# A change to a kernel

A Trainium2 kernel in Tile. Each change is traced through the code before it is run; then its result is given, and at the end why.

## The inputs

The reference program's inputs, by name, type and shape:

~~~text
x: float32 [1, 384, 384, 128]
L0_conv_norm_g: float32 [128]
L0_conv_norm_b: float32 [128]
L0_conv_Wa: float32 [128, 128]
L0_conv_ba: float32 [128]
L0_conv_Wb: float32 [128, 128]
L0_conv_bb: float32 [128]
L0_conv_Wga: float32 [128, 128]
L0_conv_bga: float32 [128]
L0_conv_Wgb: float32 [128, 128]
L0_conv_bgb: float32 [128]
L0_conv_Wo: float32 [128, 128]
L0_conv_bo: float32 [128]
L0_conv_Wgo: float32 [128, 128]
L0_conv_bgo: float32 [128]
L0_conv_normo_g: float32 [128]
L0_conv_normo_b: float32 [128]
L1_conv_W_left: float32 [128, 128]
L1_conv_b_left: float32 [128]
L1_conv_W_right: float32 [128, 128]
L1_conv_b_right: float32 [128]
L1_conv_W_gate: float32 [128, 128]
L1_conv_b_gate: float32 [128]
L1_conv_W_eq: float32 [128, 128]
L1_conv_b_eq: float32 [128]
L1_conv_W_out: float32 [128, 128]
L1_conv_b_out: float32 [128]
L1_conv_ln_scale: float32 [128]
L1_conv_ln_bias: float32 [128]
~~~

## The kernel

This version passes the check below.

~~~python
from contextlib import ExitStack
import concourse.bass as bass
import concourse.tile as tile
from concourse import mybir
from concourse.masks import make_identity
from concourse._compat import with_exitstack
FP = mybir.dt.float32
AF = mybir.ActivationFunctionType
ALU = mybir.AluOpType
AX = mybir.AxisListType
PSUM = bass.MemoryType.PSUM
DRAM = bass.MemoryType.DRAM
EPS = 1e-5
@with_exitstack
def kernel_body(ctx: ExitStack, tc: tile.TileContext, ins, out: bass.AP):
    nc = tc.nc
    ctx.enter_context(tc.manual_schedule())
    P = 128
    x = ins["x"][0]
    N, C = x.shape[1], x.shape[2]
    NB = N // P
    y_out = out[0]
    const = ctx.enter_context(tc.tile_pool(name="const", bufs=1))
    dram = ctx.enter_context(tc.tile_pool(name="dram", bufs=1, space=DRAM))
    A = dram.tile([P, N, N], FP, tag="A", name="A")
    B = dram.tile([P, N, N], FP, tag="B", name="B")
    G = dram.tile([N, N, C], FP, tag="G", name="G")
    Z = dram.tile([N, N, C], FP, tag="Z", name="Z")
    X = [dram.tile([P, P, N], FP, tag=f"X{q}", name=f"X{q}") for q in range(NB)]
    def ctile(shape, name):
        return const.tile(shape, FP, tag=name, name=name)
    ident = ctile([P, P], "ident")
    make_identity(nc, ident)
    center = ctile([P, P], "center")
    mhalf = ctile([P, 16], "mhalf")
    nc.gpsimd.memset(mhalf, -0.5)
    def column(name, q=None):
        t = ctile([P, 1], "c_" + name)
        (q or nc.sync).dma_start(out=t, in_=ins[name].rearrange("(c o) -> c o", o=1))
        return t
    def rows(name, q=None):
        t = ctile([P, C], "r_" + name)
        (q or nc.sync).dma_start(out=t, in_=ins[name].partition_broadcast(P))
        return t
    def matrix(name):
        t = ctile([P, P], "m_" + name)
        nc.sync.dma_start(out=t, in_=ins[name])
        return t
    L0, L1 = "L0_conv_", "L1_conv_"
    wT, bcol = {}, {}
    w_o0 = ctile([P, P], "w_o0")
    nb_w, ob_w = ctile([P, P], "nb_w"), ctile([P, P], "ob_w")
    def over(t, n):
        return t[:, None, :].to_broadcast([P, n, C])
    CG, CX, CT, BR = 64, 16, 4, 32
    TS = CX // CT
    NT = NB * (N // CX)
    with tc.tile_pool(name="wprep", bufs=6) as wp, tc.tile_pool(name="p1x", bufs=4) as px, tc.tile_pool(name="p1s", bufs=3) as ps, tc.tile_pool(
        name="p1o", bufs=2
    ) as po, tc.tile_pool(name="p1t", bufs=2, space=PSUM) as ppt, tc.tile_pool(
        name="p1p", bufs=6, space=PSUM
    ) as ppp:
        tiles, turned, bts, gated, b_out_of = {}, {}, {}, {}, []
        def place(n):
            rb, c = divmod(n, N // CX)
            return rb * P, c * CX
        def fetch(n, parts=1):
            if n >= NT:
                return
            r0, c0 = place(n)
            xt = px.tile([P, CX, C], FP, tag="xt", name=f"xt_{n}")
            for k in range(0, CX, CX // parts):
                nc.sync.dma_start(
                    out=xt[:, k : k + CX // parts, :], in_=x[r0 : r0 + P, c0 + k : c0 + k + CX // parts, :]
                )
            tiles[n] = {
                "x": xt,
                "st": ps.tile([P, CX, 6], FP, tag="st", name=f"st_{n}"),
                "mv": ps.tile([P, CX, 2], FP, tag="mv", name=f"mv_{n}"),
                "rstd": ps.tile([P, CX], FP, tag="rstd", name=f"rstd_{n}"),
                "off": ps.tile([P, CX], FP, tag="off", name=f"off_{n}"),
            }
        def statistics(n, t):
            if n >= NT:
                return
            for c in range(t * CT, (t + 1) * CT):
                nc.vector.bn_stats(tiles[n]["st"][:, c, :], tiles[n]["x"][:, c, :])
                nc.vector.bn_aggr(tiles[n]["mv"][:, c, :], tiles[n]["st"][:, c, :])
        def norm_factors(n, c0=0, c1=CX):
            if n >= NT:
                return
            mv, rstd, off = (tiles[n][k][:, c0:c1] for k in ("mv", "rstd", "off"))
            nc.gpsimd.tensor_scalar(rstd, mv[:, :, 1], EPS, None, ALU.add)
            nc.gpsimd.tensor_tensor(rstd, rstd, mhalf[:, 0 : c1 - c0], ALU.pow)
            nc.gpsimd.tensor_tensor(off, mv[:, :, 0], rstd, ALU.mult)
            nc.gpsimd.tensor_scalar(off, off, -1.0, None, ALU.mult)
            if c0 == 0:
                tiles[n]["zn"] = px.tile([P, CX, C], FP, tag="zn", name=f"zn_{n}", bufs=2)
        def normalise(n, t, cs=range(CT)):
            if n >= NT:
                return
            g = tiles[n]
            for c in (t * CT + k for k in cs):
                nc.scalar.activation(
                    g["zn"][:, c, :], g["x"][:, c, :], AF.Identity,
                    bias=g["off"][:, c : c + 1], scale=g["rstd"][:, c : c + 1],
                )
        def residual(n):
            if n >= NT:
                return
            r0, c0 = place(n)
            zb = po.tile([P, CX, C], FP, tag="zb", name=f"zb_{n}")
            nc.gpsimd.tensor_tensor(zb, tiles[n]["x"], over(b_out, CX), ALU.add)
            nc.gpsimd.dma_start(out=Z[r0 : r0 + P, c0 : c0 + CX, :], in_=zb)
        def turn(s):
            n, t = divmod(s, TS)
            if n >= NT:
                return
            ptr = ppt.tile([P, CT, P], FP, tag="ptr", name=f"ptr_{s}")
            for c in range(CT):
                nc.tensor.transpose(ptr[:, c, :], tiles[n]["zn"][:, t * CT + c, :], ident)
            turned[s] = ptr
        def turned_out(s):
            if s // TS >= NT:
                return
            zT = ps.tile([P, CT, P], FP, tag="zT", name=f"zT_{s}")
            nc.scalar.copy(zT, turned[s])
            turned[s] = zT
        def gate(s):
            n, t = divmod(s, TS)
            gs = gated.pop(s)
            gt = tiles[n]["gt"]
            nc.scalar.activation(gt[:, t * CT : (t + 1) * CT, :], gs, AF.Sigmoid)
            if t == TS - 1:
                r0, c0 = place(n)
                nc.gpsimd.dma_start(out=G[r0 : r0 + P, c0 : c0 + CX, :], in_=gt)
                tiles.pop(n - 1, None)
        def step(s):
            n, t = divmod(s, TS)
            r0, c0 = place(n)
            if t == 0:
                fetch(n + 3)
                if n:
                    norm_factors(n + 1)
                tiles[n]["at"] = po.tile([P, CX, P], FP, tag="at", name=f"at_{n}")
                tiles[n]["gt"] = po.tile([P, CX, C], FP, tag="gt", name=f"gt_{n}")
                if c0 % CG == 0:
                    bts[n // (CG // CX)] = po.tile([P, P, CG], FP, tag="bt", name=f"bt_{n}")
            at, bt = tiles[n]["at"], bts[n // (CG // CX)]
            k0 = c0 % CG + t * CT
            zT = turned.pop(s)
            ahead = (n + 1, t - 1) if t else (n, TS - 1)
            def proj(k):
                pk = ppp.tile([P, CT, P], FP, tag="pk", name=f"p{k}_{s}")
                nc.tensor.matmul(pk, lhsT=wT[k], rhs=zT, start=True, stop=True)
                return pk
            def sigmoid(k, pg):
                sg = ps.tile([P, CT, P], FP, tag="sg", name=f"sg{k}_{s}")
                nc.scalar.activation(sg, pg, AF.Sigmoid, bias=bcol["g" + k])
                return sg
            if n == 0:
                statistics(1, t)
                norm_factors(1, t * CT, t * CT + CT)
            statistics(n + 2, t)
            pga, pa = proj("ga"), proj("a")
            sga = sigmoid("a", pga)
            if s:
                gate(s - 1)
            normalise(*ahead, range(CT // 2))
            nc.vector.scalar_tensor_tensor(
                at[:, t * CT : (t + 1) * CT, :], pa, bcol["a"], sga, ALU.add, ALU.mult
            )
            if t == TS - 1:
                nc.gpsimd.dma_start(out=A[:, c0 : c0 + CX, r0 : r0 + P], in_=at)
            pgb = proj("gb")
            sgb = sigmoid("b", pgb)
            turn(s + 1)
            turned_out(s + 1)
            normalise(*ahead, range(CT // 2, CT))
            pb = proj("b")
            nc.vector.scalar_tensor_tensor(
                bt[:, :, k0 : k0 + CT].rearrange("d r c -> d c r"), pb, bcol["b"], sgb, ALU.add, ALU.mult
            )
            pgo = ppp.tile([P, CT, C], FP, tag="pk", name=f"pgo_{s}")
            for c in range(CT):
                nc.tensor.matmul(pgo[:, c, :], lhsT=zT[:, c, :], rhs=wT["go"], start=True, stop=True)
            gs = ps.tile([P, CT, C], FP, tag="gs", name=f"gs_{s}")
            nc.vector.tensor_tensor(gs, pgo, over(gate_bias, CT), ALU.add)
            gated[s] = gs
            if n == 1 and t < 3:
                residual(t)
            if n > 1 and t == 1:
                residual(n + 1)
            if k0 + CT == CG:
                b_out_of.extend((bt, r0, c0 + CX - CG, k) for k in range(0, P, BR))
            if t == TS - 1:
                store_b(len(b_out_of) if n == NT - 1 else 1)
        def store_b(pieces):
            for bt, r0, k0, r in b_out_of[:pieces]:
                nc.sync.dma_start(out=B[:, r0 + r : r0 + r + BR, k0 : k0 + CG], in_=bt[:, r : r + BR, :])
            del b_out_of[:pieces]
        def weight(k, q):
            w = wp.tile([P, P], FP, tag="w", name="w_" + k)
            q.dma_start(out=w, in_=ins[L0 + "W" + k])
            wT[k] = w
        def prepare(k):
            both = ppp.tile([P, CT, P], FP, tag="pk", name="w_" + k)
            pt, pb = both[:, 0, :], both[:, 1, :]
            nc.tensor.transpose(pt, wT[k], ident)
            raw = wp.tile([P, P], FP, tag="raw", name="raw_" + k, bufs=2)
            nc.vector.tensor_copy(raw, pt)
            scaled = ctile([P, P], "wT_" + k)
            nc.vector.tensor_scalar(scaled, raw, og if k == "o" else ng, None, ALU.mult)
            if k in ("go", "o"):
                bias = o_bias if k == "o" else gate_bias
                nc.tensor.matmul(pb, lhsT=ob_w if k == "o" else nb_w, rhs=raw, start=True, stop=True)
                nc.vector.tensor_tensor(bias, pb, bias, ALU.add)
            else:
                nc.tensor.matmul(pb[:, 0:1], lhsT=raw, rhs=nb, start=True, stop=True)
                nc.vector.tensor_tensor(bcol[k], pb[:, 0:1], bcol[k], ALU.add)
            wT[k] = scaled
        fetch(0, TS)
        for k in ("ga", "a", "gb", "b", "go"):
            weight(k, nc.scalar)
        ng, nb = column(L0 + "norm_g"), column(L0 + "norm_b")
        for k in ("ga", "a", "gb", "b"):
            bcol[k] = column(L0 + "b" + k)
        fetch(1)
        gate_bias = rows(L0 + "bgo")
        fetch(2)
        b_out, b_off = rows(L1 + "b_out"), column(L1 + "b_out")
        og, ob, o_bias = column(L0 + "normo_g"), column(L0 + "normo_b"), rows(L0 + "bo")
        weight("o", nc.sync)
        w_left, w_eq, w_right, w_gate, w_out = (
            matrix(L1 + k) for k in ("W_left", "W_eq", "W_right", "W_gate", "W_out")
        )
        b_left, b_eq, b_right, b_gate = (column(L1 + k) for k in ("b_left", "b_eq", "b_right", "b_gate"))
        ln_s, ln_b = rows(L1 + "ln_scale"), rows(L1 + "ln_bias")
        prepare("ga")
        prepare("a")
        for t in range(TS):
            statistics(0, t)
            norm_factors(0, t * CT, t * CT + CT)
            if t < TS - 1:
                normalise(0, t)
            if t == 0:
                turn(0)
                turned_out(0)
                prepare("gb")
                prepare("b")
                nc.vector.tensor_copy(nb_w, nb.to_broadcast([P, P]))
            if t == 1:
                prepare("go")
        for s in range(NT * TS):
            step(s)
            if s == TS:
                nc.vector.tensor_copy(ob_w, ob.to_broadcast([P, P]))
                prepare("o")
                nc.vector.tensor_scalar(center, ident, -1.0 / C, None, ALU.add)
                pc = ppp.tile([P, CT, P], FP, tag="pk", name="pc")[:, 0, :]
                nc.tensor.matmul(pc, lhsT=center, rhs=wT["o"], start=True, stop=True)
                nc.vector.tensor_copy(w_o0, pc)
                nc.vector.tensor_copy(w_o0[0:1, :], o_bias[0:1, :])
                nc.vector.tensor_tensor(w_left, w_left, w_eq, ALU.add)
                nc.vector.tensor_tensor(b_left, b_left, b_eq, ALU.add)
                nc.vector.tensor_scalar(b_right, b_right, float(N), None, ALU.mult)
                nc.vector.tensor_scalar(b_off, b_off, -1.0, None, ALU.mult)
        gate(NT * TS - 1)
    def by_third(t):
        return t.rearrange("i (q p) -> i q p", q=NB)
    sums = ctx.enter_context(tc.tile_pool(name="sums", bufs=1, reuse_waits="tile"))
    x0, s1, s2, rs0 = (sums.tile([P, NB, N], FP, tag=k, name=k) for k in ("x0", "s1", "s2", "rs0"))
    nc.gpsimd.memset(s1, 0.0)
    nc.gpsimd.memset(s2, 0.0)
    LAST, AHEAD, R = 8, 6, 4
    pl = ctx.enter_context(tc.tile_pool(name="p3l", bufs=3, reuse_waits="tile"))
    group = {}
    def load(u):
        if u % R:
            return
        xr = pl.tile([P, R, N], FP, tag="xr", name=f"xr_{u}")
        zr = pl.tile([P, R, NB, C], FP, tag="zr", name=f"zr_{u}")
        gr = pl.tile([P, R, NB, C], FP, tag="gr", name=f"gr_{u}")
        u1 = u % P
        nc.sync.dma_start(out=xr, in_=X[u // P][:, u1 : u1 + R, :])
        nc.sync.dma_start(out=gr, in_=G[u : u + R].rearrange("i (p q) c -> p i q c", q=NB))
        nc.sync.dma_start(out=zr, in_=Z[u : u + R].rearrange("i (p q) c -> p i q c", q=NB))
        g = {"x": xr, "z": zr, "g": gr}
        g["total"] = pl.tile([P, R], FP, tag="total", name=f"total_{u}", bufs=4)
        g["right"] = pl.tile([P, R], FP, tag="right", name=f"right_{u}", bufs=4)
        group[u // R] = g
    def deviation(ib, bank):
        def work(k):
            return sums.tile([P, N], FP, tag="w" + k, name=f"{k}_{ib}")
        v, t, r, sg, sd = (work(k) for k in ("v", "t", "r", "sg", "sd"))
        nc.scalar.activation(t, s1[:, ib, :], AF.Square, scale=1.0 / C)
        yield
        nc.vector.scalar_tensor_tensor(v, s2[:, ib, :], 1.0 / C, t, ALU.mult, ALU.subtract)
        nc.vector.tensor_scalar(v, v, 0.0, EPS, ALU.max, ALU.add)
        nc.scalar.activation(sg, v, AF.Sqrt)
        yield
        nc.vector.reciprocal(r, sg)
        yield
        nc.scalar.activation(t, r, AF.Square)
        nc.vector.scalar_tensor_tensor(t, t, -0.5, v, ALU.mult, ALU.mult)
        yield
        nc.vector.scalar_tensor_tensor(r, t, 1.5, r, ALU.add, ALU.mult)
        yield
        nc.vector.tensor_tensor(sd, v, r, ALU.mult)
        nc.sync.dma_start(out=X[ib][0], in_=sd)
        yield
        yield
        pr = bank(ib)
        for q in range(NB):
            nc.tensor.transpose(pr[:, q * P : (q + 1) * P], r[:, q * P : (q + 1) * P], ident)
        nc.scalar.copy(rs0[:, :, ib * P : (ib + 1) * P], pr.rearrange("p (q i) -> p q i", q=NB))
    def advance(g, n=1):
        for _ in range(n):
            next(g, None)
    with tc.tile_pool(name="p2", bufs=LAST, reuse_waits="tile") as p2, tc.tile_pool(
        name="p2s", bufs=12, reuse_waits="tile"
    ) as p2s, tc.tile_pool(name="p2p", bufs=5, space=PSUM, reuse_waits="tile") as pp2, tc.tile_pool(
        name="p2q", bufs=2, space=PSUM, reuse_waits="tile"
    ) as pq2, tc.tile_pool(name="p2t", bufs=1, space=PSUM, reuse_waits="tile") as pt2:
        factors, squares = {}, []
        def fetch(d):
            if d >= C:
                return
            ad = p2.tile([P, NB, N], FP, tag="ad", name=f"ad_{d}")
            bd = p2.tile([P, NB, N], FP, tag="bd", name=f"bd_{d}")
            nc.sync.dma_start(out=ad, in_=A[d].rearrange("(q p) i -> p q i", p=P))
            nc.sync.dma_start(out=bd, in_=B[d].rearrange("(q p) k -> p q k", p=P))
            factors[d] = ad, bd
        def add_squares():
            while squares:
                sq, ib = squares.pop()
                nc.vector.tensor_tensor(s2[:, ib, :], sq, s2[:, ib, :], ALU.add)
        def product(d, ib):
            ad, bd = factors[d]
            pm = pp2.tile([P, N], FP, tag="pm", name=f"pm_{d}_{ib}")
            for q in range(NB):
                nc.tensor.matmul(
                    pm, lhsT=ad[:, q, ib * P : (ib + 1) * P], rhs=bd[:, q, :],
                    start=(q == 0), stop=(q == NB - 1),
                )
            if d == 0:
                nc.scalar.copy(by_third(x0[:, ib, :]), pm.rearrange("i (p q) -> i q p", q=NB))
                return
            xd = p2s.tile([P, N], FP, tag="xd", name=f"xd_{d}_{ib}")
            nc.vector.tensor_tensor(
                by_third(xd), pm.rearrange("i (p q) -> i q p", q=NB), by_third(x0[:, ib, :]), ALU.subtract
            )
            add_squares()
            sq = pq2.tile([P, N], FP, tag="sq", name=f"sq_{d}_{ib}")
            nc.scalar.activation(sq, xd, AF.Square)
            squares.append((sq, ib))
            nc.gpsimd.tensor_tensor(s1[:, ib, :], s1[:, ib, :], xd, ALU.add)
            nc.sync.dma_start(out=X[ib][d], in_=xd)
        for d in range(AHEAD):
            fetch(d)
        for d in range(C - LAST):
            fetch(d + AHEAD)
            for ib in range(NB):
                product(d, ib)
        for d in range(C - LAST + AHEAD, C):
            fetch(d)
        behind = None
        for ib in range(NB):
            if ib == NB - 1:
                load(0)
                load(R)
            for d in range(C - LAST, C):
                product(d, ib)
                if behind:
                    advance(behind)
            add_squares()
            behind = deviation(
                ib, lambda b: pt2.tile([P, N], FP, tag="pr", name=f"pr_{b}")
                if b < NB - 1 else pp.tile([P, N], FP, tag="ptr", name="pr_last")
            )
        advance(behind, 2)
    with tc.tile_pool(name="p3s", bufs=4, reuse_waits="tile") as ps, tc.tile_pool(
        name="p3g", bufs=4, reuse_waits="tile"
    ) as pg3, tc.tile_pool(name="p3y", bufs=2, space=PSUM, reuse_waits="tile") as pyp, tc.tile_pool(
        name="p3p", bufs=1, space=PSUM, reuse_waits="tile"
    ) as pp:
        pairs, hs, wos = {}, {}, {}
        def of(u):
            return group[u // R], u % R
        def turn(u):
            g, i = of(u)
            ptr = pp.tile([P, N], FP, tag="ptr", name=f"ptr3_{u}")
            for q in range(NB):
                nc.tensor.transpose(ptr[:, q * P : (q + 1) * P], pairs[u][:, q, :], ident)
            pairT = ps.tile([P, N], FP, tag="pairT", name=f"pairT_{u}")
            nc.scalar.activation(pairT, ptr, AF.Identity, bias=b_off, accum_out=g["total"][:, i : i + 1])
            hs[u] = pairT
        def out_weights(u):
            g, i = of(u)
            w_o = ps.tile([P, P], FP, tag="w_o", name=f"w_o_{u}")
            nc.scalar.activation(w_o, w_out, AF.Copy, scale=g["right"][:, i : i + 1])
            wos[u] = w_o
        def gate_product(u):
            pleft, sg = hs[u]
            h = ps.tile([P, N], FP, tag="h", name=f"h_{u}", bufs=8)
            nc.vector.scalar_tensor_tensor(h, pleft, b_left, sg, ALU.add, ALU.mult)
            hs[u] = h
        def layer_1(u):
            g, i = of(u)
            if i == 0:
                g["res"] = pg3.tile([P, R, NB, C], FP, tag="res", name=f"res_{u}")
                g["st"] = pg3.tile([P, R, NB, 6], FP, tag="st3", name=f"st3_{u}")
                g["mv"] = pg3.tile([P, R, NB, 2], FP, tag="mv3", name=f"mv3_{u}")
            pf = pyp.tile([P, NB, C], FP, tag="pf", name=f"pf_{u}")
            h, w_o = hs.pop(u), wos.pop(u)
            for q in range(NB):
                nc.tensor.matmul(pf[:, q, :], lhsT=h[:, q * P : (q + 1) * P], rhs=w_o, start=True, stop=True)
            nc.vector.tensor_tensor(g["res"][:, i], pf, pairs.pop(u), ALU.add)
        def layer_0(u, v):
            now, past = 0 <= u < N, 0 <= v < N
            if now:
                g, i = of(u)
                py = pyp.tile([P, NB, C], FP, tag="py", name=f"py_{u}")
                for q in range(NB):
                    nc.tensor.matmul(
                        py[:, q, :], lhsT=g["x"][:, i, q * P : (q + 1) * P], rhs=w_o0, start=True, stop=True
                    )
                pairs[u] = ps.tile([P, NB, C], FP, tag="pair", name=f"pair_{u}", bufs=12)
            for q in range(NB):
                if now:
                    nc.vector.scalar_tensor_tensor(
                        py[:, q, :], py[:, q, :], rs0[:, q, u : u + 1], g["g"][:, i, q, :], ALU.mult, ALU.mult
                    )
                if past:
                    b, k = of(v)
                    nc.vector.bn_stats(b["st"][:, k, q, :], b["res"][:, k, q, :])
            if now:
                nc.vector.tensor_tensor(pairs[u], py, g["z"][:, i], ALU.add)
            if past:
                for q in range(NB):
                    nc.vector.bn_aggr(b["mv"][:, k, q, :], b["st"][:, k, q, :])
        def norm_factors(u):
            if u % R:
                return
            g, _ = of(u)
            rs = pg3.tile([P, R, NB], FP, tag="rs1", name=f"rs1_{u}")
            nc.gpsimd.tensor_scalar(rs, g["mv"][:, :, :, 1], EPS, None, ALU.add)
            nc.gpsimd.tensor_tensor(rs, rs, mhalf[:, 0 : R * NB].rearrange("p (r q) -> p r q", r=R), ALU.pow)
            off = pg3.tile([P, R, NB], FP, tag="off", name=f"off_{u}")
            nc.gpsimd.tensor_tensor(off, g["mv"][:, :, :, 0], rs, ALU.mult)
            nc.gpsimd.tensor_scalar(off, off, -1.0, None, ALU.mult)
            g["rs"], g["off"] = rs, off
        def normalise(u):
            g, i = of(u)
            for q in range(NB):
                nc.scalar.activation(
                    g["res"][:, i, q, :], g["res"][:, i, q, :], AF.Identity,
                    bias=g["off"][:, i, q : q + 1], scale=g["rs"][:, i, q : q + 1],
                )
        def project(u):
            pairT = hs[u]
            pleft = pyp.tile([P, N], FP, tag="pleft", name=f"pleft_{u}")
            nc.tensor.matmul(pleft, lhsT=w_left, rhs=pairT, start=True, stop=True)
            pg = pp.tile([P, 512], FP, tag="pg", name=f"pg_{u}")
            nc.tensor.matmul(pg[:, 0:N], lhsT=w_gate, rhs=pairT, start=True, stop=True)
            g = group.get(u // R - 1) if u % R == 0 else None
            if g:
                right(g, pg)
            sg = ps.tile([P, N], FP, tag="sg3", name=f"sg3_{u}")
            nc.scalar.activation(sg, pg[:, 0:N], AF.Sigmoid, bias=b_gate)
            if g:
                nc.scalar.activation(g["right"], pg[:, N : N + R], AF.Identity, bias=b_right)
            hs[u] = pleft, sg
        def right(g, pg):
            nc.tensor.matmul(pg[:, N : N + R], lhsT=w_right, rhs=g["total"], start=True, stop=True)
        def last_right(u):
            if u == N:
                g, pg = group[N // R - 1], pp.tile([P, 512], FP, tag="pg", name="pg_last")
                right(g, pg)
                nc.scalar.activation(g["right"], pg[:, N : N + R], AF.Identity, bias=b_right)
        def store(u):
            if u >= N - 2 * R:
                g, i = of(u)
                res = g["res"][:, i]
                nc.vector.tensor_tensor(res, res, over(ln_s, NB), ALU.mult)
                nc.vector.tensor_tensor(res, res, over(ln_b, NB), ALU.add)
                nc.sync.dma_start(out=y_out[u].rearrange("(p q) c -> p q c", q=NB), in_=res)
            elif u % R == 0:
                g = group.pop(u // R)
                res = g["res"].rearrange("p r q c -> p (r q) c")
                nc.gpsimd.tensor_tensor(res, res, over(ln_s, R * NB), ALU.mult)
                nc.gpsimd.tensor_tensor(res, res, over(ln_b, R * NB), ALU.add)
                nc.sync.dma_start(out=y_out[u : u + R].rearrange("i (p q) c -> p i q c", q=NB), in_=g["res"])
        stages = (
            (load, -2 * R), (gate_product, 3), (turn, 2), (out_weights, 7), (layer_1, 8), (layer_0, 0),
            (norm_factors, 12), (normalise, 13), (project, 2), (last_right, 2), (store, 17),
        )
        for u in range(N + stages[-1][1]):
            for stage, lag in stages:
                if stage is layer_0:
                    stage(u, u - 8)
                elif 0 <= u - lag < N or (stage is last_right and u - lag == N):
                    stage(u - lag)
            advance(behind)
_INS = ["x"] + [
    "L0_conv_" + k
    for k in (
        "norm_g norm_b Wa ba Wb bb Wga bga Wgb bgb Wo bo Wgo bgo normo_g normo_b".split()
    )
] + [
    "L1_conv_" + k
    for k in (
        "W_left b_left W_right b_right W_gate b_gate W_eq b_eq W_out b_out ln_scale ln_bias".split()
    )
]
_OUT = (1, 384, 384, 128)
def kernel(**inputs):
    import numpy as _np
    import concourse.bacc as _bacc
    import concourse.tile as _tile
    from concourse import mybir as _mybir
    from concourse.bass_utils import run_bass_kernel_spmd as _run
    nc = _bacc.Bacc("TRN2", target_bir_lowering=False, num_devices=1)
    arrays, args = {}, {}
    for name in _INS:
        a = _np.ascontiguousarray(inputs[name])
        arrays[f"in_{name}_dram"] = a
        args[name] = nc.dram_tensor(
            f"in_{name}_dram", a.shape, _mybir.dt.from_np(a.dtype), kind="ExternalInput"
        ).ap()
    out = nc.dram_tensor("out_0_dram", _OUT, FP, kind="ExternalOutput").ap()
    with _tile.TileContext(nc) as tc:
        kernel_body(tc, args, out)
    r = _run(nc, [arrays], core_ids=[0])
    return r.results[0]["out_0_dram"]
~~~

## The check

Each version is built for the chip and then run in the instruction-level simulator with its race detector on. The run must end, and the outputs must be finite and agree with the reference within bounds. A version can fail by a data race, a semaphore race, a deadlock, NaN or inf, wrong values, a read of memory that it has not written, or a refusal by the build. The simulator fills memory that was never written with NaN and refuses most reads of bytes that still belong to an earlier tile. Tile gives a tile its slot at its first write; tiles of one tag take their slots in the order in which the code first writes them, while other ready work may be reordered; a deadlock over slots is found when the kernel is built.

## Change 1, to the kernel above

~~~diff
--- before.py
+++ after.py
@@ -64,26 +64,29 @@
         def place(n):
             rb, c = divmod(n, N // CX)
             return rb * P, c * CX
-        def fetch(n, parts=1):
+        def fetch(n):
+            for _ in fetch_parts(n, 1):
+                pass
+        def fetch_parts(n, parts):
             if n >= NT:
                 return
             r0, c0 = place(n)
             xt = px.tile([P, CX, C], FP, tag="xt", name=f"xt_{n}")
+            tiles[n] = {
+                "x": xt,
+                "st": ps.tile([P, CX, 6], FP, tag="st", name=f"st_{n}", bufs=4),
+                "mv": ps.tile([P, CX, 2], FP, tag="mv", name=f"mv_{n}", bufs=4),
+                "rstd": ps.tile([P, CX], FP, tag="rstd", name=f"rstd_{n}", bufs=4),
+                "off": ps.tile([P, CX], FP, tag="off", name=f"off_{n}", bufs=4),
+            }
             for k in range(0, CX, CX // parts):
                 nc.sync.dma_start(
                     out=xt[:, k : k + CX // parts, :], in_=x[r0 : r0 + P, c0 + k : c0 + k + CX // parts, :]
                 )
-            tiles[n] = {
-                "x": xt,
-                "st": ps.tile([P, CX, 6], FP, tag="st", name=f"st_{n}"),
-                "mv": ps.tile([P, CX, 2], FP, tag="mv", name=f"mv_{n}"),
-                "rstd": ps.tile([P, CX], FP, tag="rstd", name=f"rstd_{n}"),
-                "off": ps.tile([P, CX], FP, tag="off", name=f"off_{n}"),
-            }
-        def statistics(n, t):
-            if n >= NT:
-                return
-            for c in range(t * CT, (t + 1) * CT):
+                yield
+        def statistics(first, last):
+            for k in range(first, min(last, NT * CX)):
+                n, c = divmod(k, CX)
                 nc.vector.bn_stats(tiles[n]["st"][:, c, :], tiles[n]["x"][:, c, :])
                 nc.vector.bn_aggr(tiles[n]["mv"][:, c, :], tiles[n]["st"][:, c, :])
         def norm_factors(n, c0=0, c1=CX):
@@ -135,12 +138,20 @@
                 r0, c0 = place(n)
                 nc.gpsimd.dma_start(out=G[r0 : r0 + P, c0 : c0 + CX, :], in_=gt)
                 tiles.pop(n - 1, None)
+        CATCH_UP = 3 * TS
+        FIRST_FACTORS = {
+            0: ((1, 0, 4),), 1: ((1, 4, 8),), 2: ((1, 8, 12),), 3: ((1, 12, 16),),
+            4: ((2, 0, 4),), 5: ((2, 4, 12),), 6: ((2, 12, 16),), 8: ((3, 0, 8),), 9: ((3, 8, 16),),
+        }
+        FIRST_RESIDUALS = {3: 0, 6: 1, 8: 2, 10: 3}
+        def columns_ahead(s):
+            return CX + CT * s + 2 * min(max(s - TS, 0), 2 * TS)
         def step(s):
             n, t = divmod(s, TS)
             r0, c0 = place(n)
             if t == 0:
                 fetch(n + 3)
-                if n:
+                if s >= CATCH_UP:
                     norm_factors(n + 1)
                 tiles[n]["at"] = po.tile([P, CX, P], FP, tag="at", name=f"at_{n}")
                 tiles[n]["gt"] = po.tile([P, CX, C], FP, tag="gt", name=f"gt_{n}")
@@ -158,15 +169,15 @@
                 sg = ps.tile([P, CT, P], FP, tag="sg", name=f"sg{k}_{s}")
                 nc.scalar.activation(sg, pg, AF.Sigmoid, bias=bcol["g" + k])
                 return sg
-            if n == 0:
-                statistics(1, t)
-                norm_factors(1, t * CT, t * CT + CT)
-            statistics(n + 2, t)
+            statistics(columns_ahead(s), columns_ahead(s + 1))
+            for m, c0, c1 in FIRST_FACTORS.get(s, ()):
+                norm_factors(m, c0, c1)
             pga, pa = proj("ga"), proj("a")
             sga = sigmoid("a", pga)
             if s:
                 gate(s - 1)
-            normalise(*ahead, range(CT // 2))
+            if s >= CATCH_UP:
+                normalise(*ahead, range(CT // 2))
             nc.vector.scalar_tensor_tensor(
                 at[:, t * CT : (t + 1) * CT, :], pa, bcol["a"], sga, ALU.add, ALU.mult
             )
@@ -176,7 +187,9 @@
             sgb = sigmoid("b", pgb)
             turn(s + 1)
             turned_out(s + 1)
-            normalise(*ahead, range(CT // 2, CT))
+            if s == 0:
+                normalise(0, 2)
+            normalise(*ahead, range(CT // 2 if s >= CATCH_UP else 0, CT))
             pb = proj("b")
             nc.vector.scalar_tensor_tensor(
                 bt[:, :, k0 : k0 + CT].rearrange("d r c -> d c r"), pb, bcol["b"], sgb, ALU.add, ALU.mult
@@ -187,9 +200,10 @@
             gs = ps.tile([P, CT, C], FP, tag="gs", name=f"gs_{s}")
             nc.vector.tensor_tensor(gs, pgo, over(gate_bias, CT), ALU.add)
             gated[s] = gs
-            if n == 1 and t < 3:
-                residual(t)
-            if n > 1 and t == 1:
+            if s < CATCH_UP:
+                if s in FIRST_RESIDUALS:
+                    residual(FIRST_RESIDUALS[s])
+            elif t == 1:
                 residual(n + 1)
             if k0 + CT == CG:
                 b_out_of.extend((bt, r0, c0 + CX - CG, k) for k in range(0, P, BR))
@@ -210,23 +224,49 @@
             raw = wp.tile([P, P], FP, tag="raw", name="raw_" + k, bufs=2)
             nc.vector.tensor_copy(raw, pt)
             scaled = ctile([P, P], "wT_" + k)
-            nc.vector.tensor_scalar(scaled, raw, og if k == "o" else ng, None, ALU.mult)
-            if k in ("go", "o"):
-                bias = o_bias if k == "o" else gate_bias
-                nc.tensor.matmul(pb, lhsT=ob_w if k == "o" else nb_w, rhs=raw, start=True, stop=True)
-                nc.vector.tensor_tensor(bias, pb, bias, ALU.add)
+            nc.vector.tensor_scalar(scaled, raw, ng, None, ALU.mult)
+            if k == "go":
+                nc.tensor.matmul(pb, lhsT=nb_w, rhs=raw, start=True, stop=True)
+                nc.vector.tensor_tensor(gate_bias, pb, gate_bias, ALU.add)
             else:
                 nc.tensor.matmul(pb[:, 0:1], lhsT=raw, rhs=nb, start=True, stop=True)
                 nc.vector.tensor_tensor(bcol[k], pb[:, 0:1], bcol[k], ALU.add)
             wT[k] = scaled
-        fetch(0, TS)
+        def last_weights():
+            nc.vector.tensor_copy(ob_w, ob.to_broadcast([P, P]))
+            nc.vector.tensor_scalar(center, ident, -1.0 / C, None, ALU.add)
+            pt = ppp.tile([P, CT, P], FP, tag="pk", name="pt_o")[:, 0, :]
+            nc.tensor.transpose(pt, wT["o"], ident)
+            raw, scaled = (wp.tile([P, P], FP, tag="raw", name=k + "_o", bufs=2) for k in ("raw", "scaled"))
+            nc.vector.tensor_copy(raw, pt)
+            nc.vector.tensor_scalar(scaled, pt, og, None, ALU.mult)
+            yield
+            nc.vector.tensor_tensor(w_left, w_left, w_eq, ALU.add)
+            nc.vector.tensor_tensor(b_left, b_left, b_eq, ALU.add)
+            yield
+            both = ppp.tile([P, CT, P], FP, tag="pk", name="both_o")
+            nc.tensor.matmul(both[:, 0, :], lhsT=center, rhs=scaled, start=True, stop=True)
+            nc.tensor.matmul(both[:, 1, :], lhsT=ob_w, rhs=raw, start=True, stop=True)
+            nc.vector.tensor_scalar(b_right, b_right, float(N), None, ALU.mult)
+            nc.vector.tensor_scalar(b_off, b_off, -1.0, None, ALU.mult)
+            nc.vector.tensor_copy(w_o0, both[:, 0, :])
+            nc.vector.tensor_tensor(o_bias, both[:, 1, :], o_bias, ALU.add)
+            nc.vector.tensor_copy(w_o0[0:1, :], o_bias[0:1, :])
+        warm = wp.tile([P, 16], FP, tag="warm", name="warm", bufs=1)
+        x_parts = fetch_parts(0, TS)
+        next(x_parts)
         for k in ("ga", "a", "gb", "b", "go"):
             weight(k, nc.scalar)
+        nc.scalar.activation(warm, mhalf, AF.Sigmoid)
         ng, nb = column(L0 + "norm_g"), column(L0 + "norm_b")
         for k in ("ga", "a", "gb", "b"):
             bcol[k] = column(L0 + "b" + k)
+            if k in ("a", "b"):
+                next(x_parts)
+        for _ in x_parts:
+            pass
+        gate_bias = rows(L0 + "bgo")
         fetch(1)
-        gate_bias = rows(L0 + "bgo")
         fetch(2)
         b_out, b_off = rows(L1 + "b_out"), column(L1 + "b_out")
         og, ob, o_bias = column(L0 + "normo_g"), column(L0 + "normo_b"), rows(L0 + "bo")
@@ -236,35 +276,28 @@
         )
         b_left, b_eq, b_right, b_gate = (column(L1 + k) for k in ("b_left", "b_eq", "b_right", "b_gate"))
         ln_s, ln_b = rows(L1 + "ln_scale"), rows(L1 + "ln_bias")
+        def first_quarter(t):
+            statistics(t * CT, t * CT + CT)
+            norm_factors(0, t * CT, t * CT + CT)
+        first_quarter(0)
+        normalise(0, 0)
         prepare("ga")
         prepare("a")
-        for t in range(TS):
-            statistics(0, t)
-            norm_factors(0, t * CT, t * CT + CT)
-            if t < TS - 1:
-                normalise(0, t)
-            if t == 0:
-                turn(0)
-                turned_out(0)
-                prepare("gb")
-                prepare("b")
-                nc.vector.tensor_copy(nb_w, nb.to_broadcast([P, P]))
-            if t == 1:
-                prepare("go")
+        turn(0)
+        turned_out(0)
+        first_quarter(1)
+        normalise(0, 1)
+        prepare("gb")
+        prepare("b")
+        first_quarter(2)
+        nc.vector.tensor_copy(nb_w, nb.to_broadcast([P, P]))
+        prepare("go")
+        first_quarter(3)
+        later = last_weights()
         for s in range(NT * TS):
             step(s)
-            if s == TS:
-                nc.vector.tensor_copy(ob_w, ob.to_broadcast([P, P]))
-                prepare("o")
-                nc.vector.tensor_scalar(center, ident, -1.0 / C, None, ALU.add)
-                pc = ppp.tile([P, CT, P], FP, tag="pk", name="pc")[:, 0, :]
-                nc.tensor.matmul(pc, lhsT=center, rhs=wT["o"], start=True, stop=True)
-                nc.vector.tensor_copy(w_o0, pc)
-                nc.vector.tensor_copy(w_o0[0:1, :], o_bias[0:1, :])
-                nc.vector.tensor_tensor(w_left, w_left, w_eq, ALU.add)
-                nc.vector.tensor_tensor(b_left, b_left, b_eq, ALU.add)
-                nc.vector.tensor_scalar(b_right, b_right, float(N), None, ALU.mult)
-                nc.vector.tensor_scalar(b_off, b_off, -1.0, None, ALU.mult)
+            if s >= CATCH_UP:
+                next(later, None)
         gate(NT * TS - 1)
     def by_third(t):
         return t.rearrange("i (q p) -> i q p", q=NB)
~~~

### Trace

1. Hunks in order. Hunk 1: `fetch` becomes a wrapper over the generator `fetch_parts`; tags `st`, `mv`, `rstd`, `off` go to 4 slots; `statistics(first, last)` takes absolute column numbers. Hunk 2: `CATCH_UP` (12), `FIRST_FACTORS`, `FIRST_RESIDUALS`, `columns_ahead`; `norm_factors(n + 1)` only from s = 12. Hunk 3: in `step`, the new statistics call and `for m, c0, c1 in FIRST_FACTORS.get(s, ())`; the first half of `normalise` only from s = 12. Hunk 4: the extra `normalise(0, 2)` at s = 0, with all four columns after `turned_out` before s = 12. Hunk 5: residuals by table. Hunk 6: `prepare` loses "o"; `last_weights` generator (tags `pk`, `raw`); tile `warm`; x parts interleaved with other loads. Hunk 7: new prelude order; `later` advanced from s = 12.

2. Constants: N = 384, C = 128, NB = 3, CX = 16, CT = 4, TS = 4, NT = 72, and 288 steps.

3. Does the generator put the tile in place before use? `tiles[n]` is set before the first `yield`, and `next(x_parts)` runs that far. Parts: one at the start, one each after columns "a" and "b", the remainder by `for _ in x_parts`. All four parts are issued before `first_quarter(0)`. `fetch(n)` drains its generator. Closed.

4. Do the statistics cover every column once, before the factors? `columns_ahead`: s=0 16, 1 20, 2 24, 3 28, 4 32, 5 38, 6 44, 7 50, 8 56, 9 62, 10 68, 11 74, 12 80, 13 84. Tile 1 ends after s = 3, tile 2 (to 48) in s = 6, tile 3 (to 64) in s = 9, tile 4 (to 80) in s = 11. The table asks (2,0,4) at s=4 with columns to 38 done, (2,4,12) at s=5 with 44, (2,12,16) at s=6 with 50, (3,0,8) at s=8 with 62, (3,8,16) at s=9 with 68. Each is covered. Tile 4 is first touched at s = 9 and fetched at s = 4. At s = 12, columns 80..84 belong to tile 5, fetched at s = 8. From there the pattern is that of n + 2. At the end `min(last, NT * CX)` stops at 1152.

5. Is `zn` normalised before it is turned? s=0: `turn(1)` uses the prelude's `normalise(0, 1)`; then quarters 2 and 3 of tile 0. s=3: `turn(4)` reads zn_1 quarter 0, written at s=1 with factors from s=0. s=8 writes (2,3) with factors of s=6; s=12 writes (3,3) with factors of s=9. s=13 takes tile 4, whose factors come at s=12. The `zn` handle is made where c0 == 0, at s = 0, 4 and 8, before each first use. zn_2 is first written at s=5 and zn_0 last read by `turn(3)` at s=2, so two slots suffice.

6. Slots of `xt` (4): xt_4 at s=4 needs xt_0's last reader, `residual(0)` at s=3. xt_5 at s=8 needs `residual(1)` at s=6; xt_6 at s=12 `residual(2)` at s=8; xt_7 at s=16 needs `normalise(3, 3)` at s=12. All stand earlier in the code. `tiles.pop(n - 1)` first drops tile 0 in `gate(7)` at s=8, after its residual. No slot cycle appears.

7. Does the new loop in `step` disturb a name? `r0, c0 = place(n)` binds c0 as the tile's column origin. Then `for m, c0, c1 in FIRST_FACTORS.get(s, ()):` binds c0 again, in the same function scope. A plain for loop keeps its last values. What reads c0 afterwards? `k0 = c0 % CG + t * CT` is earlier and safe. The later readers are `out=A[:, c0 : c0 + CX, r0 : r0 + P]` at t == 3, and `c0 + CX - CG` in `b_out_of.extend` where k0 + CT == 64.

8. Which steps are hit? With t == 3: s = 3, 7, 11, 15 and so on. The table holds s = 0 to 6, 8 and 9. Only s = 3 is in both, with entry (1, 12, 16), so c0 becomes 12 where `place(0)` gave 0. The store at s=3 goes to `A[:, 12:28, 0:128]` instead of `A[:, 0:16, 0:128]`. At s=7 no entry exists, c0 = 16, and `A[:, 16:32, 0:128]` is written. `b_out_of.extend` first runs at s = 15, outside the table, so B is intact. `residual` and `gate` have their own c0.

9. Does anything else fill `A[:, 0:12, 0:128]`? Every A store is this one line. With r0 = 0 only n = 0 to 23 write, and their origins are 0 (now 12), 16, 32 up to 368. Columns 0 to 11 for r0 = 0 stay unwritten in all 128 channels, and 12 to 15 hold data of columns 0 to 3. The later overlap on 16..27 is a write after write on one DRAM tile, which Tile's dependencies order.

10. Who reads it? `nc.sync.dma_start(out=ad, in_=A[d].rearrange("(q p) i -> p q i", p=P))` reads all of A[d], d = 0 first: partitions 0 to 11, q = 0, i = 0..127 come from bytes never written. The fill is NaN. `product(0, 0)` then takes `ad[:, 0, 0:128]` as lhsT, and contraction over partitions spreads the NaN over all of `pm`, then x0, s1, s2 and the output. This holds on every schedule.

11. Remaining places: can the build fail first? PSUM: `ptr` 2 slots and `pk` 6 of one bank each, 8 as before; pt_o and both_o rotate in `pk`. The two `both_o` matmuls use disjoint columns with no accumulation between them, so the PSUM clearing rule the Trainium skill states for a group's first matmul clears bits, not data, and harms nothing here. `raw` and `scaled` take the two `raw` slots, long free by s = 12. DVE reads at most one PSUM tensor per instruction. `w` holds six weights in six slots. SBUF growth is 640 bytes of statistics slots plus `warm`, less the 512 bytes of wT_o: small.

12. `warm` reads `mhalf`, which the memset writes. `ob`, `og` and w_left are loaded before s = 12, and `later` finishes at s = 14, within phase 1. No deadlock or illegal operand is found.

13. Weighing: the one certain fault is the rebound c0 at s = 3, leaving a 12-column strip of A unwritten. A race or build refusal is not in sight. The strip is DRAM within a live tile, partly written, so the likely sign is NaN arriving through the A load and the first product. A report worded as a read of unwritten memory is the nearest alternative; merely wrong finite values would need a fill other than NaN. Forecast: failure by NaN.

Verdict before the run: it produces NaN or inf (chance of passing: 3 in 100).

### Result

The version produced NaN or inf.

~~~text
NonfiniteError: A_62 has 1536 nan elements, 1.0416666666666665%
~~~

## Trying a fix

Steps 8 and 9 found this fault. The 1536 NaN elements are 12 columns times 128 rows, and 1536 / (384 * 384) is 1.0417%, so the percentage fits one plane `A[d]`. `A_62` is likely tile `A` with a suffix. Only the loop's names need to change.

~~~diff
--- before.py
+++ after.py
@@ -171,6 +171,6 @@
                 return sg
             statistics(columns_ahead(s), columns_ahead(s + 1))
-            for m, c0, c1 in FIRST_FACTORS.get(s, ()):
-                norm_factors(m, c0, c1)
+            for m, first, last in FIRST_FACTORS.get(s, ()):
+                norm_factors(m, first, last)
             pga, pa = proj("ga"), proj("a")
             sga = sigmoid("a", pga)
~~~

With `first` and `last` in the loop, `c0` keeps the value of `place(n)`, so the store at s = 3 goes to `A[:, 0:16, 0:128]` and no strip is left out. `step` uses neither new name elsewhere, and no tile or instruction is added. The remaining risk is a fault later in the run that the NaN hid, such as in `last_weights`; its order and slots look sound, so a pass is likely. Chance of passing: 94 in 100.

The patched version passed the check.

The pass confirms that giving the loop its own names stops the NaN, and that no second fault lay behind it in this check; the patched version was not run on a chip. The patch cures the fault: the t == 3 store at s = 3 again uses the origin from `place(n)`. It adds no ordering and gives up no part of the change. No other printed place needs the same mend. The try's "likely" on the suffix of `A_62` remains a guess.

## Why change 1 failed

The rule that decides the case is plain Python scope, and it comes from the code: a for loop's targets belong to the enclosing function and keep their last values, so a later reader of `c0` in `step` gets the loop's value. Before the change the call `norm_factors(1, t * CT, t * CT + CT)` bound neither name, which protected the A store.

On a chip. It would be harmed too: columns 0 to 11 would hold whatever the DRAM held before and columns 12 to 15 the data of columns 0 to 3, so the products would be wrong (not run).

The trace in hindsight. The forecast was right, by the right cause. Steps 7 and 8 decided it, and they hold: the rebound c0, and s = 3 as the only step both in the table and at t == 3. The result settles step 13's doubt about how the failure would be worded: the check reports NaN in A itself. The spread to the output in step 10 was not seen, since the check stopped at A. No second fault was named, and the patched version showed none.

To carry over. When a change adds a loop or unpacking inside a long function, list every name it binds and look for later readers of the same name in that scope, then work out on which trips the stale value differs from the one meant and is read, as in a DMA address, a slice or a condition.
